# A change to a kernel

A Trainium2 kernel in raw Bass. Each change is traced through the code before it is run; then its result is given, and at the end why.

## The inputs

From the reference program:

~~~python
kernel_name = 'mk_adaln_d1_jaxref_r4_9f3fa3'
~~~

The reference program's inputs, by name, type and shape:

~~~text
L0_attn_x: float32 [1, 4096, 256]
L0_attn_mem: float32 [64, 256]
L0_attn_wq: float32 [256, 256]
L0_attn_wk: float32 [256, 256]
L0_attn_wv: float32 [256, 256]
L0_attn_wo: float32 [256, 256]
L0_attn_w1: float32 [1024, 256]
L0_attn_b1: float32 [1024]
L0_attn_w2: float32 [256, 1024]
L0_attn_b2: float32 [256]
L0_attn_lin1: float32 [256, 256]
L0_attn_lin2: float32 [256, 256]
L0_attn_alpha: float32 []
L0_attn_theta: float32 []
L0_ffn_wg: float32 [64, 256]
L0_ffn_shared_w1: float32 [1536, 256]
L0_ffn_shared_w2: float32 [256, 768]
L0_ffn_expert_w1: float32 [64, 1536, 256]
L0_ffn_expert_w2: float32 [64, 256, 768]
L0_c: float32 [1, 256]
L0_wmod: float32 [256, 1536]
~~~

## The kernel

This version passes the check below. Parts that the changes do not touch are left out, as marked.

~~~python
import math
from contextlib import ExitStack
import concourse.bass as bass
from concourse import mybir
F32 = mybir.dt.float32
F32R = mybir.dt.float32r
BF16 = mybir.dt.bfloat16
I32 = mybir.dt.int32
U32 = mybir.dt.uint32
ALU = mybir.AluOpType
ACT = mybir.ActivationFunctionType
AX = mybir.AxisListType.X
P = 128
D = 256
DC = D // P
HID = 1024
# ... lines 17 to 20 left out
TOKENS = 4096
TILES = TOKENS // P
CH = 512
TPC = CH // P
CHUNKS = TOKENS // CH
E = 64
# ... lines 27 to 42 left out
def wait_past(engine, sem, value):
    if isinstance(value, int) and value <= 0:
        return
    engine.wait_ge(sem, value)
def wait_apart(engine, sem, value, passed):
    engine.wait_ge(sem, value)
    engine.sem_inc(passed, 1)
def flat(a):
    names = "abcd"[:len(a.shape) - 1]
    return a.rearrange(f"p {' '.join(names)} -> p ({' '.join(names)})")
def mm_split(nc, out, w, x, first, last):
    pairs = ((w[0], x[0]), (w[0], x[1]), (w[1], x[0]))
    for i, (a, b) in enumerate(pairs):
        ins = nc.tensor.matmul(out, a, b, start=first and i == 0, stop=last and i == 2, skip_group_check=True)
    return ins
# ... lines 58 to 69 left out
def inverse_sqrt(dve, done, calls, y, var, t, part=range(RSQRT_OPS)):
# ... lines 71 to 82 left out
LINE = 256
SHIFT = 192
UNIT = 32
ROW_BYTES = -(-ROW * 4 // UNIT) * UNIT
def to_line(nc, where, name, used):
    over = used % LINE
    if over:
        where.enter_context(nc.sbuf_tensor(name, [P, (LINE - over) // 4], F32))
def shared_buffers(nc, ctx, inner):
    def sb(where, name, shape, dt=F32):
        return where.enter_context(nc.sbuf_tensor(name, shape, dt))
# ... lines 94 to 103 left out
        "b2c": sb(inner, "b2c", [P, DC]),
# ... lines 105 to 108 left out
def cut(pair, *at):
    return tuple(t[at] for t in pair)
def memory_stage(nc, T, buf, psum, S):
    with ExitStack() as ctx:
        def sb(name, shape, dt=F32):
            return ctx.enter_context(nc.sbuf_tensor("a_" + name, shape, dt))
        def split(name, shape):
            return sb(name + "_high", shape, F32R), sb(name + "_low", shape, F32R)
        w1T, w2T, mod, ident, b1c, b2c = (buf[k] for k in ("w1T", "w2T", "mod", "ident", "b1c", "b2c"))
# ... lines 118 to 145 left out
        om, dz, zb, sg = (buf["early"][:, p * HID:(p + 1) * HID] for p in range(4))
# ... lines 147 to 161 left out
        swaT = sb("swaT", [P, DC, P])
# ... lines 163 to 169 left out
        with ExitStack() as at_first:
            raw = [at_first.enter_context(nc.sbuf_tensor(f"a_raw{i}", [P, HID], F32))[:] for i in range(8)]
# ... lines 172 to 180 left out
        def bank(b, n=CH):
            return psum[b][:, 0:n]
# ... lines 183 to 185 left out
        def mm(out, lhsT, rhs, first, last):
            return nc.tensor.matmul(out, lhsT, rhs, start=first, stop=last, skip_group_check=True)
# ... lines 188 to 196 left out
        CLEARED = E // (TILES // 2)
# ... lines 198 to 203 left out
        def _(sp):
# ... lines 205 to 240 left out
            def keep_swaT(n):
                if known(n, 1):
                    sp.wait_ge(S("swaT"), n + 1)
                    sp.dma_start(T["swaT"][bass.ds((n - 1) * P, P), :], flat(swaT[:])).then_inc(S("swaT_out"), 16)
            def clear_slots(i):
                part = bass.ds(i * CLEARED, CLEARED)
# ... lines 247 to 283 left out
        def _(pool):
# ... lines 285 to 329 left out
            def body(n, q, pairs):
# ... lines 331 to 346 left out
                pool.wait_ge(S("om"), n + 1)
                pool.wait_ge(S("h"), n + 1)
                pool.tensor_tensor(om[:], h[:], om[:], ALU.mult).then_inc(S("h_om"), 1)
                pool.wait_ge(S("h_om"), n + 1)
                wait_past(pool, S("dz"), 2 * n)
                pool.tensor_tensor(gp[:], om[:], sg[:], ALU.add).then_inc(S("gp"), 1)
# ... lines 353 to 364 left out
        def _(act):
            act.wait_ge(S("cond_in"), 16)
            act.activation(cond_s[:], cond[:], ACT.Sigmoid).then_inc(S("cond_s"), 1)
            def weight_high(name, raw, high):
                act.wait_ge(S(name), 16)
                act.copy(high, raw).then_inc(S("w_high"), 1)
            def turned(n):
# ... lines 372 to 374 left out
                act.copy(flat(xT[:]), bank(6, D)).then_inc(S("xT"), 1)
                wait_past(act, S("z_mm"), 2 * n)
                act.copy(flat(xTs[0][:]), bank(6, D)).then_inc(S("xT_high"), 1)
            def normalise(n, p, loads):
                act.wait_ge(S(f"x_in{p}"), loads * 16)
                m = n - 1
                act.activation(psum[6][:, D:2 * D], x_in[p][:], ACT.Identity, scale=rstd[:, bass.ds(m, 1)],
                               bias=offset[:, bass.ds(m, 1)]).then_inc(S("xn"), 1)
            def error_high(m, pm):
                act.wait_ge(S("e"), m + 1)
                wait_past(act, S("dW_mm"), 4 * m - 4 - 4 * pm)
                act.copy(es[pm][0][:], e[:]).then_inc(S("e_high"), 1)
                act.wait_ge(S("eT_mm"), m + 1)
                wait_past(act, S("dh_mm"), 2 * m)
                act.copy(flat(eT[0][:]), bank(2, D)).then_inc(S("eT_high"), 1)
                wait_past(act, S("swaT_out"), (m - 1) * 16)
                act.copy(flat(swaT[:]), psum[2][:, D:2 * D]).then_inc(S("swaT"), 1)
# ... lines 392 to 407 left out
            def body(n, q, pairs):
# ... lines 409 to 420 left out
                if known(n, 1):
                    act.wait_ge(S("v_mm"), n + 1)
                    wait_past(act, S("o_mm"), n)
                    act.copy(v[:, p, :], bank(1, D)).then_inc(S("v"), 1)
# ... lines 425 to 427 left out
                act.copy(xms[q][0][:], xm[:]).then_inc(S("xm_high"), 1)
# ... lines 429 to 437 left out
                if not known(n, 1):
                    act.wait_ge(S("v_mm"), n + 1)
                    act.copy(v[:, p, :], bank(1, D)).then_inc(S("v"), 1)
# ... lines 441 to 443 left out
                act.activation(om[:], zb[:], ACT.Sigmoid, scale=-1.0).then_inc(S("om"), 1)
# ... lines 445 to 453 left out
                act.copy(flat(probT[:, 2:4, :, :]), bank(2)).then_inc(S("probT_hi"), 1)
                for g in range(2):
                    act.wait_ge(S("hT_mm"), 2 * n + g + 1)
                    wait_past(act, S("pred_mm"), n)
                    act.copy(flat(hT[0][:, 4 * g:4 * g + 4, :]), bank(3 + g)).then_inc(S("hT_high"), 1)
# ... lines 459 to 468 left out
                act.copy(hsp[p][0][:], h[:]).then_inc(S("h_high"), 1)
# ... lines 470 to 480 left out
                act.copy(swa[:], psum[7][:, D:2 * D]).then_inc(S("swa"), 1)
# ... lines 482 to 488 left out
            act.copy(flat(hT[0][:]), first_xT(buf)).then_inc(S("xT_first_high"), 1)
            dz_high(LAST, 0)
            for j in range(4):
                act.wait_ge(S("dW"), 4 * (LAST - 1) + j + 1)
                k, part = j // 2, slice((j % 2) * CH, (j % 2 + 1) * CH)
                act.copy(w1T[0][:, k, part], dW1T[:, k, part]).then_inc(S("w_high"), 1)
            for g in range(4):
                act.wait_ge(S("w2T_mm"), g + 1)
                act.copy(flat(w2T[0][:, 2 * g:2 * g + 2, :]), bank(W2T_AT[g])).then_inc(S("w_high"), 1)
            act.wait_ge(S("w_high"), 14)
        @block.vector
        def _(dve):
            def weight_low(i, raw, pair):
                dve.wait_ge(S("w_high"), i)
                dve.tensor_tensor(pair[1], raw, pair[0].bitcast(F32), ALU.subtract).then_inc(S("w_low"), 1)
# ... lines 504 to 542 left out
            def error_low(m, pm):
# ... lines 544 to 548 left out
                dve.wait_ge(S("swaT"), m + 1)
# ... lines 550 to 566 left out
            def gather_dW(b, into, banks, js=range(4)):
                for j in js:
                    part = into[:, j // 2, (j % 2) * CH:(j % 2 + 1) * CH]
                    dve.wait_ge(S("dW_mm"), 4 * b + j + 1)
                    wait_past(dve, S("dW"), 4 * b + j - 7)
                    dve.tensor_tensor(part, part, bank(banks[j]), ALU.add).then_inc(S("dW"), 1)
# ... lines 573 to 575 left out
            def body(n, q, pairs):
# ... lines 577 to 581 left out
                dve.tensor_tensor(kT[1][:, :, p, :], psum[0][:, D:2 * D].rearrange("p (c t) -> p c t", c=DC),
                                  kT[0][:, :, p, :].bitcast(F32), ALU.subtract).then_inc(S("qk"), 1)
# ... lines 584 to 604 left out
                for g in range(2):
                    dve.wait_ge(S("z_mm"), 2 * n + g + 1)
                    wait_past(dve, S("h"), n)
                    wait_past(dve, S("om"), n)
# ... lines 609 to 694 left out
            def w1_low(j):
                k, part = j // 2, slice((j % 2) * CH, (j % 2 + 1) * CH)
# ... lines 697 to 710 left out
        def _(pe):
# ... lines 712 to 735 left out
            def backward(m):
# ... lines 737 to 739 left out
                for g in range(2):
                    for k in range(DC):
                        ins = mm_split(nc, bank((7, 0)[g]), cut(eT, slice(None), k, slice(None)),
                                       cut(w2n, slice(None), k, slice(g * CH, (g + 1) * CH)), k == 0, k == DC - 1)
                    ins.then_inc(S("dh_mm"), 1)
            def gradient_w2(b, tiles, banks):
                pe.wait_ge(S("e_low"), b + len(tiles))
                pe.wait_ge(S("h_low"), b + len(tiles))
                for j in range(4):
                    yield j
                    for t in tiles:
                        ins = mm_split(nc, bank(banks[j]),
                                       cut(es[t], slice(None), slice((j // 2) * P, (j // 2 + 1) * P)),
                                       cut(hsp[t], slice(None), slice((j % 2) * CH, (j % 2 + 1) * CH)),
                                       t == tiles[0], t == tiles[-1])
                    ins.then_inc(S("dW_mm"), 1)
            def gradient_w1(b, tiles, banks):
                pe.wait_ge(S("xm_low"), b - 1 + len(tiles))
                pe.wait_ge(S("dz_low"), 2 * (b - 1 + len(tiles)))
                for j in range(4):
                    yield j
                    for t, at in enumerate(tiles):
                        ins = mm_split(nc, bank(banks[j]),
                                       cut(xms[at], slice(None), slice((j // 2) * P, (j // 2 + 1) * P)),
                                       cut(dzs[t], slice(None), slice((j % 2) * CH, (j % 2 + 1) * CH)),
                                       t == 0, at == tiles[-1])
                    ins.then_inc(S("dW_mm"), 1)
            def gradient(n, q):
                if q % 2 == 0:
                    part = gradient_w2(n - 2, (0, 1), (1, 2, 3, 4))
                else:
                    part = gradient_w1(n - 2, ((q + 1) % 4, (q + 2) % 4), (1, 2, 3, 4))
                for j in part:
# ... lines 773 to 778 left out
            def values(n):
# ... lines 780 to 783 left out
                for k in range(DC):
                    ins = mm_split(nc, bank(1, D), cut(xTs, slice(None), k, slice(None)),
                                   cut(wv, slice(None), k, slice(None)), k == 0, k == DC - 1)
                ins.then_inc(S("v_mm"), 1)
            def hidden_layer(n, g, ks):
                for k in ks:
                    ins = mm_split(nc, bank(5 + g), cut(xTs, slice(None), k, slice(None)),
                                   cut(w1T, slice(None), k, slice(g * CH, (g + 1) * CH)), k == 0, k == DC - 1)
                if ks[-1] == DC - 1:
                    ins.then_inc(S("z_mm"), 1)
            def body(n, q, pairs):
# ... lines 795 to 799 left out
                for j in range(4):
                    for k in range(DC):
                        ins = mm(psum[0][:, j * P:(j + 1) * P], wqk[:, j // 2, k, (j % 2) * P:(j % 2 + 1) * P],
# ... lines 803 to 813 left out
                for c in range(DC):
                    for i, (left, right) in enumerate(((0, 0), (0, 1), (1, 0))):
                        for b in range(2):
                            rows = slice(b * DH, (b + 1) * DH)
                            ins = mm(psum[3 + b][:, c * D:(c + 1) * D], qT[left][rows, c, :], kT[right][rows, c, :, :],
# ... lines 819 to 860 left out
                for c in range(DC):
                    for t in range(2):
                        for b in range(2):
                            hd = 2 * c + b
                            ins = mm(psum[5][b * DH:(b + 1) * DH, c * P:(c + 1) * P],
# ... lines 866 to 870 left out
                for k in range(HC):
# ... lines 872 to 875 left out
                    ins = mm_split(nc, bank(7, D), cut(hT, slice(None), k, slice(None)),
                                   cut(w2T, slice(None), k, slice(None)), k == 0, k == HC - 1)
# ... lines 878 to 881 left out
                for k in range(DC):
                    ins = mm(psum[7][:, D:2 * D], oT[:, k, :], woT[:, k, :], k == 0, k == DC - 1)
# ... lines 884 to 886 left out
            def last_w1(at, t, first, last):
                for j in range(4):
                    ins = mm_split(nc, bank(3 + j),
                                   cut(xms[at], slice(None), slice((j // 2) * P, (j // 2 + 1) * P)),
                                   cut(dzs[t], slice(None), slice((j % 2) * CH, (j % 2 + 1) * CH)), first, last)
# ... lines 892 to 919 left out
            for g in range(4):
                for j in (2 * g, 2 * g + 1):
                    ins = mm_split(nc, psum[W2T_AT[g]][:, (j % 2) * D:(j % 2 + 1) * D],
                                   cut(hsp[0], slice(None), slice(j * P, (j + 1) * P)),
                                   cut(es[0], slice(None), slice(None)), False, j % 2 == 1)
# ... lines 925 to 928 left out
            for j in range(HC):
                mm(psum[3][:, j:j + 1], dz_sum[:, j * P:(j + 1) * P], ones[:, 0:1], True, True)
            for j in range(DC):
                ins = mm(psum[3][:, HC + j:HC + j + 1], e_sum[:, j * P:(j + 1) * P], ones[:, 0:1], True, True)
            ins.then_inc(S("db_mm"), 1)
def token_stage(nc, ctx, T, buf, psum, S):
    def sb(name, shape, dt=F32):
        return ctx.enter_context(nc.sbuf_tensor("b_" + name, shape, dt))
# ... lines 937 to 943 stand in the diff
    s2T = split("s2T", [P, FC, D])
    to_line(nc, ctx, "b_shift_2", 2 * SHIFT - SHIFT)
    h2 = split("h2", [P, HC, CH])
    to_line(nc, ctx, "b_line", SHIFT)
    before = sb("before", [P, P], BF16)
    every = sb("every", [P, P], BF16)
    slot_base = sb("slot_base", [P, E])
    carry = sb("carry", [P, E])
    xT = sb("xT", [P, TPC, D])
# ... lines 953 to 964 stand in the diff
    gate = sb("gate", [P, TPC, E])
    rest = sb("rest", [P, TPC, E])
# ... lines 967 to 973 stand in the diff
    moments = sb("moments", [P, TPC, 2])
    rstd = sb("rstd", [P, TPC])
    half = sb("half", [P, TPC])
    lmax = sb("lmax", [P, TPC])
    gsum = sb("gsum", [P, TPC])
    grec = sb("grec", [P, TPC])
    top = sb("top", [P, TPC, TOPK])
    wsum = sb("wsum", [P, TPC])
    wrec = sb("wrec", [P, TPC])
# ... lines 983 to 988 stand in the diff
        return nc.tensor.matmul(out, lhsT, rhs, start=first, stop=last, skip_group_check=True)
    def wide(a, n):
        return a.unsqueeze(2).to_broadcast([P, TPC, n])
    def rows_of(a):
        return a.unsqueeze(1).to_broadcast([P, TPC, D])
    def block_of(a, k):
        return a[:, :, k * P:(k + 1) * P]
    def by_tile(a):
        return a.rearrange("p (t n) -> p t n", t=TPC)
    gT, sil, gTs = hidden, [hidden[:, FC + p, :] for p in range(2)], h2
    x2_last, hm_last = xT, swaT
    s1_flat = [flat(t[:]) for t in s1T]
    s1_raw, at = [], 0
    for t in (row[0], buf["last_row"], hT):
        n = min(math.prod(t.shape[1:]), DC * 2 * FFN - at)
        s1_raw.append((slice(at, at + n), flat(t[:])[:, 0:n]))
        at += n
    s2_raw = hidden[:, 0:FC // 2, :].rearrange("p j n -> p (j n)")
    base = g2
    x_rows = T["x"].rearrange("(c t p) d -> p (c t) d", p=P, t=TPC)
    xT_tiles = T["xT"].rearrange("(c t p) d -> p (c t) d", p=P, t=TPC)
    swaT_tiles = T["swaT"].rearrange("(c t p) d -> p (c t) d", p=P, t=TPC)
# ... lines 1011 to 1013 left out
    LIN2_BANK, LIN2_FIRST = (7, 0), (7, 2)
# ... lines 1015 to 1022 left out
    def sync(sp, first_weights):
# ... lines 1024 to 1028 left out
        def load_swaT(c):
            wait_past(sp, S("parts"), c)
            sp.dma_start(swaT[:], swaT_tiles[:, tiles(c), :]).then_inc(S("swaT_in"), 16)
        def load(c):
            wait_past(sp, S("x2"), c)
            sp.dma_start(x[:], x_rows[:, tiles(c), :]).then_inc(S("x_in"), 16)
# ... lines 1035 to 1044 stand in the diff
        sp.wait_ge(S("h2_low"), 4)
        sp.dma_start(s2_raw, T["s2T"].rearrange("p k n -> p (k n)")).then_inc(S("s2_in"), 16)
        load_xT(2)
        load_swaT(1)
        load(1)
        with sp.Fori(1, CHUNKS - 2) as c:
            load_xT(c + 2)
            load_swaT(c + 1)
            store(c)
            load(c + 1)
        load_swaT(CHUNKS - 1)
# ... lines 1056 to 1059 left out
    def gpsimd(pool):
# ... lines 1061 to 1068 left out
        pool.iota(token[:], pattern=[[P, TPC]], base=0, channel_multiplier=1).then_inc(S("route_const"), 1)
        def tokens(c, row, p=None):
            if p is not None and (not isinstance(c, int) or c > 2):
                wait_apart(pool, S(f"row_out{p}"), sent(c, p), S("passed_pool"))
            pool.tensor_copy(row[:, :, D + E:ROW].bitcast(I32), token[:].unsqueeze(2)).then_inc(S("row_id"), 1)
# ... lines 1074 to 1080 stand in the diff
            if at:
                wait_apart(pool, S(at[0]), at[1], S("passed_pool"))
        def scatter(c, row, index, ks, done, step=None):
            wait_apart(pool, S("weight"), c, S("passed_pool"))
            wait_apart(pool, S("row_x"), c, S("passed_pool"))
            wait_apart(pool, S("index"), c, S("passed_pool"))
            for k in ks:
                if step:
# ... lines 1089 to 1098 stand in the diff
            routed_chunk(c, 1, pace)
            routed_chunk(c + 1, 0, pace)
        def pace_last(c, k):
            at = (None, ("sh_mm", (c - 1) * 2 * FC + 5), ("sh_mm", (c - 1) * 2 * FC + 10), ("gate_mm", c + 1),
# ... lines 1103 to 1113 left out
    def scalar(act):
        def turned_rows(c, banks):
            for g in range(2):
                act.wait_ge(S("hT_mm"), 2 * c - 1 + g)
                act.copy(hT[:, :, g * D:(g + 1) * D],
                         bank(banks[g]).rearrange("p (k t) -> p k t", k=DC)).then_inc(S("hT"), 1)
        def late(c):
            act.wait_ge(S("hT"), 2 * c)
            act.copy(flat(hTs[0][:]), flat(hT[:])).then_inc(S("hT_high"), 1)
            act.wait_ge(S("lg"), c)
            act.activation(gate[:], lg[:], ACT.Exp).then_inc(S("gate_exp"), 1)
        def copy_rows(c, hm, row, p):
            wait_past(act, S(f"row_out{p}"), sent(c, p))
            act.copy(row[:, :, 0:D], hm[:]).then_inc(S("row_x"), 1)
        def gT_high(c, j):
            act.wait_ge(S("gT"), (c - 1) * FC + j + 1)
            act.copy(gTs[0][:, j, :], gT[:, j, :]).then_inc(S("gT_high"), 1)
        def silu(c, banks, j):
            act.wait_ge(S("sh_mm"), (c - 1) * 2 * FC + 2 * j + 1)
            wait_past(act, S("gT"), (c - 1) * FC + max(j - 1, 0))
            act.activation(sil[j % 2], bank(banks[2 * j]), ACT.Silu).then_inc(S("sil"), 1)
        def late_shared(c, banks):
            for j in range(FC):
                silu(c, banks, j)
                if j > 0:
                    gT_high(c, j - 1)
            gT_high(c, FC - 1)
        def x_high(c):
# ... lines 1142 to 1147 stand in the diff
                    act.wait_ge(S("z_mm"), c * HC + j + 1)
                    wait_past(act, S("so_mm"), 2 * (c - 1))
                    act.activation(hidden[:, j, :], bank((BANK_Z if after else BANK_FIRST)[j]), ACT.Silu, bias=b1c[:, j:j + 1])\
                       .then_inc(S("h2"), 1)
                if j > 0:
                    act.wait_ge(S("h2"), c * HC + j)
                    wait_past(act, S("om_mm"), 2 * c)
                    act.copy(h2[0][:, j - 1, :], hidden[:, j - 1, :]).then_inc(S("h2_high"), 1)
            if after:
                turned_rows(c, (0, 1))
                late(c)
            if not after:
                act.wait_ge(S("s1_in"), 16 * len(s1_raw))
                for cols, raw in s1_raw:
                    act.copy(s1_flat[0][:, cols], raw).then_inc(S("s1_high"), 1)
            if more:
                x_high(c + 1)
# ... lines 1165 to 1175 stand in the diff
                late_shared(c, BANK_SH)
        body(0, False, True)
        act.wait_ge(S("s2_in"), 16)
        act.copy(flat(s2T[0][:]), s2_raw).then_inc(S("s2_high"), 1)
# ... lines 1180 to 1199 left out
        act.copy(buf["last_row"][:, :, 0:D], hm_last[:]).then_inc(S("row_x"), 1)
        late_shared(CHUNKS, BANK_END)
    def vector(dve):
        def clamps():
            dve.tensor_scalar(mod[:, 4, :], mod[:, 4, :], 1.0, None, ALU.add)
            clamp = hm
            for j, g in enumerate((2, 5)):
# ... lines 1207 to 1217 left out
        def low(out, raw, high):
            return dve.tensor_tensor(out, raw, high.bitcast(F32), ALU.subtract)
        def x_low(c):
            dve.wait_ge(S("xT_high"), c)
            low(xTs[1][:], xT[:], xTs[0][:]).then_inc(S("xT_low"), 1)
        def h2_low(c):
            for g in range(4):
                dve.wait_ge(S("h2_high"), c * HC + 2 * g + 2)
                part = slice(2 * g, 2 * g + 2)
                low(flat(h2[1][:, part, :]), flat(hidden[:, part, :]), flat(h2[0][:, part, :]))\
                    .then_inc(S("h2_low"), 1)
        def scores(c, at):
# ... lines 1230 to 1233 left out
            dve.tensor_tensor(lg[:], lp, wide(lmax[:], E), ALU.subtract).then_inc(S("lg"), 1)
        def hT_low(c):
            dve.wait_ge(S("hT_high"), c)
            low(flat(hTs[1][:]), flat(hT[:]), flat(hTs[0][:])).then_inc(S("hT_low"), 1)
        def route(c, row, p=None):
# ... lines 1239 to 1249 left out
            for t in range(TPC):
                dve.match_replace(out=rest[:, t, :], in_to_replace=top[:, t, :], in_values=gate[:, t, :],
                                  imm_value=-1.0)
            dve.tensor_reduce(wsum[:], top[:], AX, ALU.add).then_inc(S("rest"), 1)
            dve.wait_ge(S("rest"), c)
            dve.tensor_scalar(wsum[:], wsum[:], F32_EPS, None, ALU.max)
            dve.tensor_scalar(chosen_b[:], rest[:], 0.0, None, ALU.is_lt)
            dve.tensor_scalar(chosen[:], rest[:], 0.0, None, ALU.is_lt).then_inc(S("chosen"), 1)
# ... lines 1258 to 1263 left out
        def slots_of(c, index, p=None):
# ... lines 1265 to 1272 left out
            dve.scalar_tensor_tensor(out=fits[:], in0=rank[:], scalar=float(CAP), in1=chosen[:],
                                     op0=ALU.is_lt, op1=ALU.mult)
            dve.tensor_tensor(slot[:], slot_base[:].unsqueeze(1).to_broadcast([P, TPC, E]), rank[:], ALU.subtract)\
               .then_inc(S("fits"), 1)
            dve.wait_ge(S("fits"), c)
            dve.tensor_tensor(slot[:], slot[:], fits[:], ALU.mult).then_inc(S("slot"), 1)
# ... lines 1279 to 1286 left out
        def merge(c):
            dve.wait_ge(S("gated"), 4 * c + 2)
            dve.tensor_tensor(g1[:], g1[:], swaT[:], ALU.mult)
            dve.wait_ge(S("gated"), 4 * c + 4)
            dve.tensor_tensor(g2[:], g2[:], om[:], ALU.mult).then_inc(S("parts"), 1)
            dve.wait_ge(S("parts"), c + 1)
            dve.tensor_tensor(g1[:], g1[:], g2[:], ALU.add).then_inc(S("merged"), 1)
        def gT_low(c, j):
            dve.wait_ge(S("gT_high"), (c - 1) * FC + j + 1)
            low(gTs[1][:, j, :], gT[:, j, :], gTs[0][:, j, :]).then_inc(S("gT_low"), 1)
        def gated(c, banks, j):
# ... lines 1298 to 1300 left out
            dve.tensor_tensor(gT[:, j, :], bank(banks[2 * j + 1]), sil[j % 2], ALU.mult).then_inc(S("gT"), 1)
        def shared(c, banks):
            for j in range(FC):
                gated(c, banks, j)
# ... lines 1305 to 1307 left out
        def base_rows(c, merges, x2, base=base):
            dve.wait_ge(S("merged"), merges)
            for g in range(2):
                dve.wait_ge(S("so_mm"), 2 * c - 1 + g)
                if not isinstance(c, int) or c < CHUNKS:
                    wait_past(dve, S("base_out"), (c - 1) * 16)
# ... lines 1314 to 1317 left out
                dve.tensor_tensor(base[:, 2 * g:2 * g + 2, :], base[:, 2 * g:2 * g + 2, :],
                                  x2[:, 2 * g:2 * g + 2, :], ALU.add).then_inc(S("base"), 1)
        def residual(c, x2, hm, last):
            dve.wait_ge(S("x_in"), 16 * (c + 1))
            for g in range(2):
                dve.wait_ge(S("mT_mm"), 2 * c + g + 1)
                if g == 0 and not last:
                    wait_past(dve, S("base"), 2 * c)
                dve.tensor_tensor(x2[:, 2 * g:2 * g + 2, :], bank((5 if last else 2) + g).rearrange("p (t d) -> p t d", t=2),
# ... lines 1327 to 1329 left out
            dve.tensor_tensor(x2[:], x2[:], x[:], ALU.add).then_inc(S("x2"), 1)
            dve.wait_ge(S("x2"), c + 1)
            for t in range(TPC):
                ins = dve.bn_stats(stats[:, t, :], x2[:, t, :])
# ... lines 1334 to 1343 left out
            for t in range(TPC):
                ins = dve.tensor_scalar(hm[:, t, :], x2[:, t, :], moments[:, t, 0:1], rstd[:, t:t + 1],
                                        ALU.subtract, ALU.mult)
            ins.then_inc(S("hn"), 1)
            dve.wait_ge(S("hn"), c + 1)
            dve.tensor_tensor(hm[:], hm[:], rows_of(mod[:, 4, :]), ALU.mult).then_inc(S("hscaled"), 1)
            dve.wait_ge(S("hscaled"), c + 1)
            dve.tensor_tensor(hm[:], hm[:], rows_of(mod[:, 3, :]), ALU.add).then_inc(S("hm"), 1)
        def body(c, after, more, p=None):
            h2_low(c)
            if after:
# ... lines 1355 to 1357 left out
            else:
                for i, (cols, raw) in enumerate(s1_raw):
                    dve.wait_ge(S("s1_high"), i + 1)
                    low(s1_flat[1][:, cols], raw, s1_flat[0][:, cols]).then_inc(S("s1_low"), 1)
                x_low(c + 1)
            for m in range(DC):
                dve.wait_ge(S("om_mm"), 2 * c + m + 1)
# ... lines 1365 to 1370 stand in the diff
                shared(c, BANK_SH)
            merge(c)
            if not after:
                dve.wait_ge(S("s2_high"), 1)
                low(flat(s2T[1][:]), s2_raw, flat(s2T[0][:])).then_inc(S("s2_low"), 1)
            if more:
                if after:
                    x_low(c + 1)
                    base_rows(c, c + 1, x2)
                residual(c, x2, hm, False)
            else:
                for j in (0, 1):
                    gated(c, BANK_LAST, j)
                residual(c, x2_last, hm_last, True)
        for g in range(4):
# ... lines 1386 to 1391 stand in the diff
        with dve.Fori(3, LAST, 2) as c:
            body(c, True, True, 1)
            body(c + 1, True, True, 0)
        body(LAST, True, False, 1)
# ... lines 1396 to 1406 left out
        base_rows(CHUNKS - 1, CHUNKS, x2)
        shared(CHUNKS, BANK_END)
        base_rows(CHUNKS, CHUNKS, x2_last, last_base(buf))
    def tensor(pe):
        def turn(out, src):
            return nc.tensor.transpose(out, src, ident[:])
        def turn_rows(c, hm, banks=(0, 1)):
            pe.wait_ge(S("hm"), c)
            for g in range(2):
                for b in range(4):
                    k, t = b // 2, 2 * g + b % 2
                    ins = turn(psum[banks[g]][:, b * P:(b + 1) * P], hm[:, t, k * P:(k + 1) * P])
                ins.then_inc(S("hT_mm"), 1)
        def gates(c, at=2):
            pe.wait_ge(S("hT"), 2 * c)
            for t in range(TPC):
                for k in range(DC):
                    ins = mm(psum[at][:, t * E:(t + 1) * E], hT[:, k, t * P:(t + 1) * P], wgT[:, k, :],
                             k == 0, k == DC - 1)
            ins.then_inc(S("gate_mm"), 1)
        def ranks(c):
            pe.wait_ge(S("chosen"), c)
            flat = chosen_b[:].rearrange("p t e -> p (t e)")
            mm(psum[1][:, 0:TPC * E], every[:], flat, True, True)
            mm(psum[1][:, D:D + TPC * E], before[:], flat, True, True).then_inc(S("rank_mm"), 1)
        def shared_up(c, banks, step, blocks=range(2 * FC)):
            for i in blocks:
                j, part = i // 2, i % 2
# ... lines 1435 to 1437 left out
                col = (FC + j if part == 0 else j) * P
                for k in range(DC):
                    ins = mm_split(nc, bank(banks[i]), cut(s1T, slice(None), k, slice(col, col + P)),
                                   cut(hTs, slice(None), k, slice(None)), k == 0, k == DC - 1)
                ins.then_inc(S("sh_mm"), 1)
        def shared_down(c, order=((0, 0, range(FC)), (0, 1, range(FC)), (1, 0, range(FC)), (1, 1, range(FC)))):
            seen = -1
            for g, t, ks in order:
                for k in ks:
# ... lines 1447 to 1449 left out
                    ins = mm_split(nc, psum[6 + g][:, t * D:(t + 1) * D],
                                   cut(gTs, slice(None), k, slice((2 * g + t) * P, (2 * g + t + 1) * P)),
                                   cut(s2T, slice(None), k, slice(None)), k == 0, k == FC - 1)
# ... lines 1453 to 1457 left out
        def amid(c, i):
            if i == 0:
                routed(c)
            if i == 1:
                pe.wait_ge(S("om"), 2 * c + 2)
# ... lines 1463 to 1466 left out
        def before_merge(c, i):
            if i == 0:
                routed(c)
                pe.wait_ge(S("om"), 2 * c + 2)
# ... lines 1471 to 1477 left out
        def at_end(c, i):
# ... lines 1479 to 1481 left out
                ranks(c)
            if i == 5:
                pe.wait_ge(S("carry"), c * TPC)
            if i == 6:
# ... lines 1486 to 1493 stand in the diff
            for j in js:
                if not after and j >= 4:
                    pe.wait_ge(S("w2T_low"), j - 3)
                if j in (2, 3):
                    wait_past(pe, S("x2_raw"), 2 * c - 3 + j)
                if j == 6 and after:
                    wait_past(pe, S("base_raw"), 2 * c - 2)
                for k in range(DC):
                    ins = mm_split(nc, bank((BANK_Z if after else BANK_FIRST)[j]), cut(w1T, slice(None), k, slice(j * P, (j + 1) * P)),
                                   [block_of(a, k) for a in xTs], k == 0, k == DC - 1)
                ins.then_inc(S("z_mm"), 1)
# ... lines 1505 to 1512 stand in the diff
                turn_rows(c, hm)
            pe.wait_ge(S("h2"), c * HC + 7)
            gate_of_attention(c, 1)
            if after:
                gates(c)
            pe.wait_ge(S("h2"), c * HC + 5)
            for m in range(DC):
                for k in range(HC):
                    if m == 0 and k % 2 == 0:
                        pe.wait_ge(S("h2_low"), c * 4 + k // 2 + 1)
                    ins = mm_split(nc, bank(3 + m), cut(w2T, slice(None), k, slice(m * P, (m + 1) * P)),
                                   cut(h2, slice(None), k, slice(None)), k == 0, k == HC - 1)
# ... lines 1525 to 1536 stand in the diff
            if last:
                shared_up(c, BANK_LAST, lambda i: before_merge(c, i), range(4))
            if not after:
                hidden_layer(1, True, range(AHEAD))
            pe.wait_ge(S("merged"), c + 1)
            for g in range(2):
                for b in range(4):
                    t, k = 2 * g + b // 2, b % 2
                    ins = turn(psum[(5 if last else 2) + g][:, b * P:(b + 1) * P], g1[:, t, k * P:(k + 1) * P])
                ins.then_inc(S("mT_mm"), 1)
# ... lines 1547 to 1550 left out
        pe.wait_ge(S("s1_low"), len(s1_raw))
# ... lines 1552 to 1575 left out
def expert_stage(nc, ctx, T, buf, held, psum, S, B):
    def sb(name, shape, dt=F32):
        return ctx.enter_context(nc.sbuf_tensor("c_" + name, shape, dt))
# ... lines 1579 to 1590 left out
    to_line(nc, ctx, "c_shift", LINE - SHIFT)
    w2s = [split(f"w2s{p}", [P, FC, D]) for p in range(2)]
    to_line(nc, ctx, "c_shift_2", SHIFT)
# ... lines 1594 to 1600 left out
    H = FC // 2
# ... lines 1602 to 1604 left out
    def quarter(j):
        return slice(j * REST, (j + 1) * REST)
    def mm(out, lhsT, rhs, first, last):
        return nc.tensor.matmul(out, lhsT, rhs, start=first, stop=last, skip_group_check=True)
# ... lines 1609 to 1628 left out
    def first_weights(sp):
        sp.wait_ge(B("lin_mm"), 4 * CHUNKS)
# ... lines 1631 to 1633 left out
    def sync(sp):
# ... lines 1635 to 1637 left out
        def step(n, q, i):
            first = isinstance(n, int) and n < RING
# ... lines 1640 to 1658 left out
            if isinstance(n, int) and n == 1:
                sp.wait_ge(B("base"), 2 * CHUNKS)
                out_rows = T["out"][0:TOKENS, :].rearrange("(c t p) d -> p (c t) d", p=P, t=TPC)
                sp.dma_start(out_rows[:, TOKENS // P - TPC:TOKENS // P, :], last_base(buf)).then_inc(S("base_out"), 16)
# ... lines 1663 to 1668 left out
    def scalar(act):
# ... lines 1670 to 1674 left out
        def g_high(n, q, g):
            act.wait_ge(S("gT"), 2 * n + g + 1)
            wait_past(act, S("y_mm"), n - 1)
            act.copy(gTs[q % 2][0][:, g * H:(g + 1) * H, :], gT[q][:, g * H:(g + 1) * H, 0:P]).then_inc(S("g_high"), 1)
        def step(n, q, i):
# ... lines 1680 to 1683 left out
            act.copy(xT[p][:, :, 0:P], by_block[:, 0])
            act.copy(xT[p][:, :, P:CAP], by_block[:, 1, :, quarter(q % QUAD)]).then_inc(S("xT"), 1)
            if not isinstance(n, int) or n >= 1:
# ... lines 1687 to 1691 left out
            act.copy(flat(w2s[p][0][:]), flat(w2[q])).then_inc(S("w2_high"), 1)
# ... lines 1693 to 1696 left out
    def vector(dve):
        def low(out, raw, high):
            return dve.tensor_tensor(out, raw, high.bitcast(F32), ALU.subtract)
        def product(n, q, i, g):
            dve.wait_ge(S("sil"), 2 * n + g + 1)
            dve.wait_ge(S("h_mm"), 4 * n + 2 * g + 2)
            if g == 0 and (not isinstance(n, int) or n >= RING):
# ... lines 1704 to 1706 left out
        def g_low(n, q, g):
            part = slice(g * H, (g + 1) * H)
            dve.wait_ge(S("g_high"), 2 * n + g + 1)
            low(gTs[q % 2][1][:, part, :], gT[q][:, part, 0:P], gTs[q % 2][0][:, part, :]).then_inc(S("g_low"), 1)
# ... lines 1711 to 1722 left out
        def step(n, q, i):
            static = isinstance(n, int)
# ... lines 1725 to 1737 left out
            low(flat(w2s[q % 2][1][:]), flat(w2[q]), flat(w2s[q % 2][0][:])).then_inc(S("w2_low"), 1)
# ... lines 1739 to 1744 left out
    def gpsimd(pool):
# ... lines 1746 to 1751 left out
        def step(n, q, i):
            if q % QUAD == 0 and not isinstance(n, int):
                wait_apart(pool, S("added"), n * 32, S("passed_pool"))
# ... lines 1755 to 1758 left out
            wait_apart(pool, S("y_rest"), groups_of(n) if isinstance(n, int) else quad_of(q, i) + 1, S("passed_pool"))
            wait_apart(pool, S("y"), n + 1, S("passed_pool"))
            add(y[q][:], x[q][:, D + E:ROW].bitcast(U32))
            wait_apart(pool, S(f"token_in{q}"), (i + 1) * 16, S("passed_pool"))
            add(y_rest[p][quarter(j), :], token_rest[q][:, 1:2].bitcast(U32))
        last_slot = pool.to_reg(E * CAP - 1)
        def level(k, at, count):
            wait_apart(pool, S(at), count, S("passed_pool"))
            scatter_rows(pool, T, buf["last_row"], buf["last_index"], (k,), last_slot, lambda k: B(f"level{k}"))
        def held_level(k, at, count):
            wait_apart(pool, S(at), count, S("passed_pool"))
# ... lines 1770 to 1778 left out
        pool.wait_ge(B("base_out"), 16 * (CHUNKS - 1))
        pool.wait_ge(S("base_out"), 16)
        experts(pool, step)
    def tensor(pe):
# ... lines 1783 to 1802 left out
        def up(n, p, g):
            for part in range(2):
                wait_past(pe, S("sil" if part == 0 else "gT"), 2 * n - 1 + g)
# ... lines 1806 to 1886 left out
def kernel(**inputs):
# ... lines 1888 to 1923 left out
    T = {k: nc.dram_tensor("in_" + k, v.shape, mybir.dt.from_np(v.dtype), kind="ExternalInput").ap()
         for k, v in arrays.items()}
    T["out"] = nc.dram_tensor("out_rows", (TOKENS + CAP, D), F32, kind="ExternalOutput").ap()
    T["xT"] = nc.dram_tensor("xT_tiles", (TOKENS, D), F32, kind="Internal").ap()
    T["swaT"] = nc.dram_tensor("swaT_tiles", (TOKENS, D), F32, kind="Internal").ap()
# ... lines 1929 to 1932 left out
~~~

## The check

Each version is built for the chip and then run in the instruction-level simulator with its race detector on. The run must end, and the outputs must be finite and agree with the reference within bounds. A version can fail by a data race, a semaphore race, a deadlock, NaN or inf, wrong values, a read of memory that it has not written, or a refusal by the build. The simulator fills memory that was never written with NaN and refuses most reads of bytes that still belong to an earlier tile.

## Change 1, to the kernel above

~~~diff
--- before.py
+++ after.py
@@ -937,7 +937,7 @@
     def split(name, shape):
         return sb(name + "_high", shape, F32R), sb(name + "_low", shape, F32R)
     w1T, w2T, mod, ident, b1c, b2c = (buf[k] for k in ("w1T", "w2T", "mod", "ident", "b1c", "b2c"))
-    linT = sb("linT", [P, 2, DC, D])
+    linT_high = sb("linT_high", [P, 2, DC, D], F32R)
     wgT = sb("wgT", [P, DC, E])
     s1T = split("s1T", [P, DC, 2 * FFN])
     to_line(nc, ctx, "b_shift", LINE - 2 * SHIFT % LINE)
@@ -953,12 +953,14 @@
     xTs = [t[:].rearrange("p j n -> p (j n)").rearrange("p (t d) -> p t d", t=TPC) for t in buf["pair"]]
     swaT = sb("swaT", [P, TPC, D])
     hidden = buf["early"][:].rearrange("p (j n) -> p j n", j=HC)
-    om = sb("om", [P, TPC, D])
-    g1 = sb("g1", [P, TPC, D])
-    g2 = sb("g2", [P, TPC, D])
+    with ExitStack() as plain:
+        om, g1, g2 = (plain.enter_context(nc.sbuf_tensor("b_" + name, [P, TPC, D], F32)) for name in ("om", "g1", "g2"))
+    low_swaT, high_swaT, high_om = (sb(name, [P, TPC, D], F32R) for name in ("low_swaT", "high_swaT", "high_om"))
     x = sb("x", [P, TPC, D])
     x2 = sb("x2", [P, TPC, D])
-    hm = sb("hm", [P, TPC, D])
+    with ExitStack() as plain:
+        hm = plain.enter_context(nc.sbuf_tensor("b_hm", [P, TPC, D], F32))
+    low_om = sb("low_om", [P, TPC, D], F32R)
     hT = sb("hT", [P, DC, CH])
     hTs = split("hT", [P, DC, CH])
     lg = sb("lg", [P, TPC, E])
@@ -967,7 +969,7 @@
     chosen = sb("chosen", [P, TPC, E])
     chosen_b = sb("chosen_b", [P, TPC, E], BF16)
     rank = sb("rank", [P, TPC, E])
-    fits = sb("fits", [P, TPC, E])
+    fits = rest
     slot = sb("slot", [P, TPC, E])
     token = sb("token", [P, TPC], I32)
     stats = sb("stats", [P, TPC, 6])
@@ -983,6 +985,9 @@
     slot8 = sb("slot8", [P, TPC, TOPK])
     index = [sb(f"index{p}", [P, TPC, TOPK], U32) for p in range(2)]
     row = [sb(f"row{p}", [P, TPC, ROW]) for p in range(2)]
+    linT = (linT_high, sb("linT_low", [P, 2, DC, D], F32R))
+    lin_raw = x2[:].rearrange("p t d -> p (t d)")
+    swaTs, oms = (high_swaT, low_swaT), (high_om, low_om)
     def bank(b, n=CH):
         return psum[b][:, 0:n]
     def mm(out, lhsT, rhs, first, last):
@@ -1035,10 +1040,10 @@
         def store(c):
             sp.wait_ge(S("base"), 2 * c)
             sp.dma_start(out_rows[:, tiles(c - 1), :], base[:]).then_inc(S("base_out"), 16)
+        sp.dma_start(lin_raw, T["linT"].rearrange("p a k d -> p (a k d)")).then_inc(S("lin_in"), 16)
+        load_swaT(0)
         for cols, raw in s1_raw:
             sp.dma_start(raw, T["s1T"].rearrange("p k n -> p (k n)")[:, cols]).then_inc(S("s1_in"), 16)
-        load_swaT(0)
-        sp.dma_start(linT[:], T["linT"]).then_inc(S("lin_in"), 16)
         sp.dma_start(wgT[:], T["wgT"]).then_inc(S("wg_in"), 16)
         load(0)
         load_xT(1)
@@ -1074,7 +1079,15 @@
             wait_apart(pool, S("row_id"), c, S("passed_pool"))
             pool.tensor_scalar(token[:], token[:], float(CH), None, ALU.add).then_inc(S("token"), 1)
             wait_apart(pool, S("token"), c, S("passed_pool"))
+        def split_swaT(c):
+            pool.wait_ge(S("swaT_in"), 16 * (c + 1))
+            wait_past(pool, S("mT_mm"), 2 * c)
+            pool.tensor_copy(flat(high_swaT[:]), flat(swaT[:])).then_inc(S("swaT_high"), 1)
+            pool.wait_ge(S("swaT_high"), c + 1)
+            pool.tensor_tensor(flat(low_swaT[:]), flat(swaT[:]), flat(high_swaT[:]).bitcast(F32), ALU.subtract).then_inc(S("swaT_low"), 1)
         def pace(c, k):
+            if k == 4:
+                split_swaT(c + 1)
             at = (None, ("sh_mm", (c - 1) * 2 * FC + 9), ("sh_mm", c * 2 * FC), ("so_mm", 2 * c),
                   ("z_mm", (c + 1) * HC + 5), ("lin_mm", (c + 1) * 4 + 1), ("om_mm", (c + 1) * 2 + 1),
                   ("om_mm", (c + 1) * 2 + 2))[k]
@@ -1089,10 +1102,14 @@
                     step(c, k)
                 scatter_rows(pool, T, row, index, (k,), last_slot, done)
         last_slot = pool.to_reg(E * CAP - 1)
-        pool.wait_ge(S("s1_low"), len(s1_raw))
+        pool.wait_ge(S("lin_in"), 16)
+        pool.tensor_copy(flat(linT[0][:]), lin_raw).then_inc(S("lin_high"), 1)
         def routed_chunk(c, p, step):
             tokens(c, row[p], p)
             scatter(c, row[p], index[p], range(TOPK), lambda k: S(f"row_out{p}"), step)
+        split_swaT(0)
+        pool.wait_ge(S("s1_low"), len(s1_raw))
+        split_swaT(1)
         routed_chunk(1, 1, pace)
         routed_chunk(2, 0, pace)
         with pool.Fori(3, LAST, 2) as c:
@@ -1142,6 +1159,13 @@
             act.wait_ge(S("xT_in"), 16 * c)
             wait_past(act, S("z_mm"), c * HC)
             act.copy(xTs[0][:], xT[:]).then_inc(S("xT_high"), 1)
+        def om_high(c):
+            wait_past(act, S("mT_mm"), 2 * c)
+            wait_past(act, S("base_out"), (c - 1) * 16)
+            for m in range(DC):
+                act.wait_ge(S("om_mm"), 2 * c + m + 1)
+                act.activation(block_of(high_om, m), by_tile(bank(3 + m)), ACT.Identity, bias=b2c[:, m:m + 1])\
+                   .then_inc(S("om_high"), 1)
         def body(c, after, more, p=None):
             for j in range(HC + 1):
                 if j < HC:
@@ -1165,11 +1189,10 @@
             if after:
                 copy_rows(c, hm, row[p], p)
             for g, (dst, banks) in enumerate(((g1, (5, 6)), (g2, LIN2_BANK if after else LIN2_FIRST))):
+                if g == 1:
+                    om_high(c)
                 for m in range(DC):
-                    act.wait_ge(S("lin_mm"), c * 4 + 2 * g + m + 1)
-                    wait_past(act, S("mT_mm"), 2 * c)
-                    if g == 1:
-                        wait_past(act, S("base_out"), (c - 1) * 16)
+                    act.wait_ge(S("lin_mm"), c * 4 + 2 * g + (m + 1 if g else DC))
                     act.activation(block_of(dst, m), by_tile(bank(banks[m])), ACT.Sigmoid)\
                        .then_inc(S("gated"), 1)
             if after and more:
@@ -1365,6 +1388,9 @@
                 wait_past(dve, S("parts"), c)
                 dve.tensor_scalar(block_of(om, m), by_tile(bank(3 + m)), b2c[:, m:m + 1], None, ALU.add)\
                    .then_inc(S("om"), 1)
+                dve.wait_ge(S("om_high"), 2 * c + m + 1)
+                dve.wait_ge(S("om"), 2 * c + m + 1)
+                low(block_of(low_om, m), block_of(om, m), block_of(high_om, m)).then_inc(S("om_low"), 1)
             if after:
                 slots_of(c, index[p], p)
             if after and more:
@@ -1386,6 +1412,8 @@
             low(flat(w2T[1][:, 2 * g:2 * g + 2, :]), bank(W2T_AT[g]), flat(w2T[0][:, 2 * g:2 * g + 2, :]))\
                 .then_inc(S("w2T_low"), 1)
         clamps()
+        dve.wait_ge(S("lin_high"), 1)
+        low(flat(linT[1][:]), lin_raw, flat(linT[0][:])).then_inc(S("lin_low"), 1)
         body(0, False, True)
         body(1, True, True, 1)
         body(2, True, True, 0)
@@ -1486,8 +1514,22 @@
                 pe.wait_ge(S("base_raw"), 2 * c - 2)
         def gate_of_attention(c, m):
             for k in range(DC):
-                ins = mm(bank(5 + m), linT[:, 0, k, m * P:(m + 1) * P], block_of(swaT, k), k == 0, k == DC - 1)
+                ins = mm_split(nc, bank(5 + m), cut(linT, slice(None), 0, k, slice(m * P, (m + 1) * P)),
+                               [block_of(a, k) for a in swaTs], k == 0, k == DC - 1)
             ins.then_inc(S("lin_mm"), 1)
+        def gate_of_memory(c, banks):
+            for k in range(DC):
+                pe.wait_ge(S("om_high"), 2 * c + k + 1)
+                for a, part in enumerate((0, 1)):
+                    for m in range(DC):
+                        mm(bank(banks[m]), linT[part][:, 1, k, m * P:(m + 1) * P], block_of(high_om, k),
+                           k == 0 and a == 0, False)
+                pe.wait_ge(S("om_low"), 2 * c + k + 1)
+                for m in range(DC):
+                    ins = mm(bank(banks[m]), linT[0][:, 1, k, m * P:(m + 1) * P], block_of(low_om, k),
+                             False, k == DC - 1)
+                    if k == DC - 1:
+                        ins.then_inc(S("lin_mm"), 1)
         def hidden_layer(c, after, js):
             if after:
                 pe.wait_ge(S("xT_low"), c)
@@ -1505,8 +1547,8 @@
         def body(c, after, last=False, begun=0):
             hidden_layer(c, after, range(begun, HC))
             if not after:
-                pe.wait_ge(S("lin_in"), 16)
-            pe.wait_ge(S("swaT_in"), 16 * (c + 1))
+                pe.wait_ge(S("lin_low"), 1)
+            pe.wait_ge(S("swaT_low"), c + 1)
             pe.wait_ge(S("h2"), c * HC + 6)
             gate_of_attention(c, 0)
             if after:
@@ -1525,12 +1567,7 @@
                 ins.then_inc(S("om_mm"), 1)
             if after:
                 ranks(c)
-            for k in range(DC):
-                pe.wait_ge(S("om"), 2 * c + k + 1)
-                for m in range(DC):
-                    ins = mm(bank((LIN2_BANK if after else LIN2_FIRST)[m]), linT[:, 1, k, m * P:(m + 1) * P], block_of(om, k), k == 0, k == DC - 1)
-                    if k == DC - 1:
-                        ins.then_inc(S("lin_mm"), 1)
+            gate_of_memory(c, LIN2_BANK if after else LIN2_FIRST)
             if after and not last:
                 shared_up(c, BANK_SH, lambda i: amid(c, i))
                 shared_down(c)
~~~

### Trace

1. Hunks in order.
- `linT` becomes `linT_high` (F32R, same bytes).
- `om`, `g1`, `g2` are allocated in an ExitStack that closes; `low_swaT`, `high_swaT`, `high_om` follow.
- `hm` is allocated and freed the same way; `low_om` follows.
- `fits = rest`.
- New `linT_low`; `lin_raw` is a view of `x2`; pairs `swaTs`, `oms`.
- SP: `T["linT"]` loads into `lin_raw` first, then `load_swaT(0)`.
- Pool: `split_swaT` (`swaT_high`, `swaT_low`), called in `pace` at `k == 4`.
- Pool prologue: copy to `linT[0]` (`lin_high`), `split_swaT(0)`, `split_swaT(1)`.
- ACT: `om_high` reads banks 3, 4 and writes `high_om`.
- ACT: gate waits changed; the `mT_mm` and `base_out` waits move into `om_high`.
- DVE: `low_om` (`om_low`).
- DVE: `linT[1]` (`lin_low`).
- PE: split `gate_of_attention`, new `gate_of_memory`.
- PE: waits on `lin_low`, `swaT_low`.
- PE: the old `om` loop is replaced by `gate_of_memory`.

2. Aliases. Each tile is 4·256·4 = 4096 bytes per partition. Memory is freed when its context exits, so with tiles placed in allocation order the pairs are `om`/`low_swaT`, `g1`/`high_swaT`, `g2`/`high_om` and `hm`/`low_om`. `base = g2` therefore also shares with `high_om`. The new waits fit this: `mT_mm` guards `g1`, and `base_out` guards `g2`. Space grows by `linT_low`, 4096 bytes, less 1024 for `fits`; the total cannot be formed.

3. `high_swaT` over `g1`. Pool waits `mT_mm >= 2c`, so the transposes of `g1` for chunk c-1 are done. For c=0 there is no wait; c=1 needs 2; c=7 needs 14. May the sigmoid write `g1` while PE still reads `high_swaT`? The wait is now `lin_mm >= 4c + 2` for both m, which covers both `gate_of_attention` calls. The dropped `mT_mm` wait is implied by PE order, since `lin_mm` 4c+2 follows `mT_mm` 2c. Each name is written before it is read in each chunk.

4. `low_swaT` over `om`. Pool's write for chunk c follows `mT_mm >= 2c`, which follows `merged >= c`, which follows `g2 * om` of c-1. DVE writes `om` after `om_mm >= 2c+m+1`, and PE issues those matmuls after both attention gates. The Trainium skill, "TensorE: Matmul & The Clock Gate", states that matmuls complete in program order, so the reads of `low_swaT` are finished. PE's waits on `om` in `amid` and `before_merge` are still fed by DVE.

5. `high_om` over `g2`/`base`. `om_high(c)` waits `base_out >= 16(c-1)`: c=2 needs 16, the `store(1)`. `base_rows(c-1)` runs in DVE `body(c-1)` after `merge(c-1)`, and its store is that same count. For c=1, `mT_mm >= 2` covers `merge(0)`'s read of `g2`. The `g2` sigmoid at m=0 waits `lin_mm >= 4c+3`. In `gate_of_memory` at k=1, the increment for m=0 sits on the first `low_om` matmul, after all `high_om` matmuls, so `high_om` is dead by then.

6. `low_om` over `hm`. `hm` of `residual(c-1)` is read by PE `turn_rows(c, hm)` and by ACT `copy_rows(c, hm, ...)`. The first precedes `om_mm` on PE. `copy_rows` precedes `om_high(c)` on ACT, and DVE waits `om_high >= 2c+m+1`. DVE holds no printed wait on `row_x` before this write, so the order rests on the in-order ACT queue: a later ACT increment stands for the earlier read. In the other direction, `residual(c)` writes `hm` after `mT_mm >= 2c+1`, which follows `gate_of_memory(c)`.

7. `lin_raw` in `x2`. The DMA gives `lin_in` 16, Pool copies and gives `lin_high` 1, DVE subtracts and gives `lin_low` 1. `residual(0)` overwrites `x2` after `mT_mm >= 1`, which PE reaches only after `lin_low >= 1`. The DMA is now SP's first printed one in this stage; what orders it against earlier users of those bytes is in lines left out.

8. `swaT` readers. Pool now reads `swaT`. `load_swaT(c+1)` waits `parts >= c+1`; `merge(c)` needs `gated`, then `lin_mm`, then `swaT_low >= c+1`, so Pool's reads are complete. `hm_last = swaT` is written after `mT_mm` of the last chunk, later than `split_swaT(7)`.

9. Pool counts. The prologue makes splits 0 and 1. `pace(c, 4)` makes split c+1: c=1 gives 2, c=2 gives 3, and the loop with c=3, 5 gives 4, 5, 6, 7. That is eight splits, `swaT_low` 8, matching PE at c=7. `pace_last` shows none. Is there a cycle? Split c+1 waits `mT_mm >= 2c+2`, and `body(c)` reaching `mT_mm` needs `index[p]` and `row[p]` free from routed chunk c-2 only. `tokens(1)` now comes after split 1, which needs `mT_mm >= 2` from `body(0)`, where no routing occurs. No cycle appears.

10. Banks 3 and 4, a new reader. ACT: `act.wait_ge(S("om_mm"), 2 * c + m + 1)` then reads `bank(3 + m)`. DVE: `dve.wait_ge(S("om_mm"), 2 * c + m + 1)`, `wait_past(dve, S("parts"), c)`, then `tensor_scalar(block_of(om, m), by_tile(bank(3 + m)), ...)`. Is either ordered behind the other? DVE's wait on `om_high` comes after its PSUM read, not before. ACT's waits are `mT_mm`, `base_out` and `om_mm`; none involves `om`. At c=0, m=0: ACT waits only `om_mm >= 1` after the `g1` sigmoids; DVE has run `x_low(1)` and waits `om_mm >= 1`. Both read all 512 columns of bank 3 on 128 partitions, released by one increment. The same holds for bank 4, and for c=3 (`om_mm` 7, 8) and c=7 (15, 16). The Trainium skill, "PSUM — Partial Sum Buffer", states that two engines on one bank and quadrant at once raise a collision, ScalarE read with VectorE read included, and that colliding readers get wrong data. The nearby pairs are ordered: `w2T_low` and `w2T` copies share `W2T_AT` banks behind waits partly left out, and `turned` has its own two reads of bank 6 on ACT. This pair is unordered.

11. Later writers of banks 3, 4. PE passes `om_high >= 2c+2` and `om_low >= 2c+2` inside `gate_of_memory`, and `om_low` follows DVE's read. Both readers finish before any later matmul.

12. Accumulation. Banks 7 and 0 (7 and 2 at c=0) hold separate groups; `start` is set at k=0, a=0 for each m, and each group has three products per k. Flags are consistent.

13. `fits = rest`. `route` ends its reads of `rest` with the `chosen` increment; `slots_of` writes `fits` after rank results, which PE gives after `chosen >= c`. The next `match_replace` writes follow the `slot` step of the earlier chunk. The `slots_of` waits are partly left out.

14. Legality. Pool's new operands are all SBUF. Whether Pool may write F32R, the Trainium skill does not say. F32R views are separate tensors, each written as F32R before PE reads it.

15. Weighing. The aliases, counts and cycles close on printed lines, with step 6 resting on ACT queue order. The unordered ACT and DVE reads of bank 3, then bank 4, exist on every schedule from chunk 0. The forecast is a PSUM bank conflict at `om_high(0)`, reported as a race; the doubt is whether the detector counts read against read.

Verdict before the run: it fails with a data race (chance of passing: 42 in 100).

### Result

The version failed with a data race.

~~~text
PsumBankConflict: PSUM bank conflict (core 0): Activation READ(bank3) and the earlier DVE READ(bank3) both use PSUM bank 3, partitions 0-31, and nothing orders them: the earlier instruction is DVE instruction #1253 and engine Activation is only synchronized with DVE instructions through #1248.
Prior Instruction I-6513 : DVE TensorScalarPtr wait:S[b_om_mm]>=1 out=[dt.float32@b_om_set:[[1024, 128], [256, 4], [1, 128]]] in=[dt.float32@bank3_set:[[512, 128], [1, 512]], dt.float32@b2c_set:[[2, 128], [1, 1]]] op0=AluOpType.add reverse0=False op1=AluOpType.bypass reverse1=False apply_transpose=False is_tensor_scalar_addr=False is_scalar_tensor_tensor=False is_tensor_tensor_scan=False negate_second_output=False  update:S[b_om]++1
Current Instruction I-5169 : ACT Activation wait:S[b_om_mm]>=1 out=[dt.float32r@b_high_om_set:[[1024, 128], [256, 4], [1, 128]]] in=[dt.float32@bank3_set:[[512, 128], [1, 512]], dt.float32@b2c_set:[[2, 128], [1, 1]], 1, 0] func=ActivationFunctionType.Identity  update:S[b_om_high]++1
~~~

## Trying a fix

Step 10 found this: DVE instruction #1253, I-6513, and ACT's I-5169 both read bank 3 after `b_om_mm >= 1`; Activation is synchronized with DVE only through #1248. DVE's existing `om_high` wait must precede its PSUM read, which mends bank 4 too.

~~~diff
--- before.py
+++ after.py
@@ -1387,7 +1387,7 @@
                 dve.wait_ge(S("om_mm"), 2 * c + m + 1)
                 wait_past(dve, S("parts"), c)
+                dve.wait_ge(S("om_high"), 2 * c + m + 1)
                 dve.tensor_scalar(block_of(om, m), by_tile(bank(3 + m)), b2c[:, m:m + 1], None, ALU.add)\
                    .then_inc(S("om"), 1)
-                dve.wait_ge(S("om_high"), 2 * c + m + 1)
                 dve.wait_ge(S("om"), 2 * c + m + 1)
                 low(block_of(low_om, m), block_of(om, m), block_of(high_om, m)).then_inc(S("om_low"), 1)
~~~

The increment of `om_high` sits on ACT's read, so DVE now reads each bank after ACT has finished, with counts and space unchanged. `om_high(c)` never waits for `om` of its own chunk, and its `base_out` and `mT_mm` counts come from earlier chunks, so no cycle appears. The remaining risk is a fault hidden behind the first: a shared buffer in a later chunk, or `fits = rest`, whose waits are partly left out. A pass is favoured. Chance of passing: 80 in 100.

The patched version passed the check.

The run confirms that this order clears the conflict, with no race or deadlock behind it; the patched version was not run on a chip. The patch cures the fault: DVE's PSUM read now follows ACT's, so the two no longer overlap on one bank. DVE's read now also stands behind the other waits of `om_high(c)`, and ACT may still read bank 4 while DVE reads bank 3. ACT waiting on `om` before its read would also order them.

## Why change 1 failed

The rule is in the Trainium skill, "PSUM — Partial Sum Buffer": two engines may not use one bank and 32-partition quadrant at once, reads against reads included. Before the change DVE was the only printed reader of this result, so `om_mm` sufficed.

A run on a chip can be harmed: by that page, overlapping reads raise `PSUM_COLLISION` with status 1004 and mostly return wrong data.

The trace in hindsight. Step 10 decided it. The message settles step 15's doubt: the detector counts read against read.

Step 9's "from routed chunk c-2 only" is false: PE's `pe.wait_ge(S("swaT_low"), c + 1)` also makes `body(c)`, from c=2, wait for the split that `pace(c-1, 4)` makes in routed chunk c-1. Its conclusion of no cycle holds, as the patched version ran to the end.

The patched version keeps the `low_om` write over `hm` with no printed `row_x` wait (step 6), the F32R copy on Pool (step 14) and `fits = rest` (step 13). Build and simulator accept them; on the chip, not run.

Step 2 rested on a guess about allocator placement. Steps 7 and 13, and step 10's aside on `W2T_AT`, rested on left-out lines.

To carry over. When a change lets a second engine use a PSUM bank and quadrant, reads included and whatever the columns, check that something orders its use with the other engine's, or let it read an SBUF copy; two waits on the same matmul semaphore do not by themselves order the two.
